# Attention phase: the section-maximum step on the vector engine gets its own place in the static schedule, and the transpose of the maxima is placed after it

A Trainium2 kernel in raw Bass, reviewed for correctness before it was run.

## The reference

~~~python
import numpy as np
import jax
import jax.numpy as jnp
def _softmax(x, axis=-1):
    return jax.nn.softmax(x, axis=axis)
def _gelu(x):
    return jax.nn.gelu(x, approximate=True)
def _silu(x):
    return jax.nn.silu(x)
def _sigmoid(x):
    return jax.nn.sigmoid(x)
def _layernorm(x, axis=-1, eps=1e-05):
    m = jnp.mean(x, axis=axis, keepdims=True)
    v = jnp.var(x, axis=axis, keepdims=True)
    return (x - m) / jnp.sqrt(v + eps)
def _scatter_add(tgt, idx, src, axis=0):
    return tgt.at[idx].add(src)
def _segment_sum(src, seg, n):
    return jax.ops.segment_sum(src, seg, n)
kernel_name = 'mk_macaron_d2_jaxref_r8_86cc9d'
def setup_inputs(seed: int=0):
    np.random.seed(seed)
    _w = jnp.asarray
    def _L0_attn_setup():
        import jax, jax.numpy as jnp
        import numpy as np
        B, S, E, H = (2, 256, 128, 16)
        key = jax.random.key(seed)
        k0, k1, k2 = jax.random.split(key, 3)
        x = jax.random.normal(k0, (B, S, E), jnp.float32)
        w_in = jax.random.normal(k1, (3 * E, E), jnp.float32) / np.sqrt(E)
        b_in = jnp.zeros((3 * E,), jnp.float32)
        w_out = jax.random.normal(k2, (E, E), jnp.float32) / np.sqrt(E)
        b_out = jnp.zeros((E,), jnp.float32)
        return {'x': x, 'w_in': w_in, 'b_in': b_in, 'w_out': w_out, 'b_out': b_out}
    _L0_attn_in = _L0_attn_setup()
    def _L0_ffn_setup():
        import jax, jax.numpy as jnp
        import numpy as np
        DIM = 128
        INTER = 64
        E = 16
        TOPK = 4
        N_GROUPS = 4
        TOPK_GROUPS = 2
        ROUTE_SCALE = 1.0
        INIT_STD = 0.02
        B, S = (2, 128)
        key = jax.random.key(seed)
        ks = jax.random.split(key, 8)
        return {'x': jax.random.normal(ks[0], (B, S, DIM), jnp.float32), 'gate_w': jax.random.normal(ks[1], (E, DIM), jnp.float32) * INIT_STD, 'gate_bias': jnp.zeros((E,), jnp.float32), 'w1': jax.random.normal(ks[2], (E, INTER, DIM), jnp.float32) * INIT_STD, 'w2': jax.random.normal(ks[3], (E, DIM, INTER), jnp.float32) * INIT_STD, 'w3': jax.random.normal(ks[4], (E, INTER, DIM), jnp.float32) * INIT_STD, 'ws1': jax.random.normal(ks[5], (INTER, DIM), jnp.float32) * INIT_STD, 'ws2': jax.random.normal(ks[6], (DIM, INTER), jnp.float32) * INIT_STD, 'ws3': jax.random.normal(ks[7], (INTER, DIM), jnp.float32) * INIT_STD}
    _L0_ffn_in = _L0_ffn_setup()
    def _L1_attn_setup():
        import jax, jax.numpy as jnp
        import numpy as np
        GROUP = 64
        MAX_REL = 32
        def _silu(x):
            return x * jax.nn.sigmoid(x)
        def _ln(x, w, b, eps=1e-05):
            m = x.mean(-1, keepdims=True)
            v = ((x - m) ** 2).mean(-1, keepdims=True)
            return (x - m) / jnp.sqrt(v + eps) * w + b
        def _rope(x):
            n, d = (x.shape[-2], x.shape[-1])
            half = d // 2
            pos = jnp.arange(n, dtype=x.dtype)
            inv_freq = 10000.0 ** (-jnp.arange(half, dtype=x.dtype) / half)
            sinusoid = pos[:, None] * inv_freq[None, :]
            sin, cos = (jnp.sin(sinusoid), jnp.cos(sinusoid))
            x1, x2 = (x[..., :half], x[..., half:])
            return jnp.concatenate([x1 * cos - x2 * sin, x2 * cos + x1 * sin], axis=-1)
        key = jax.random.key(seed)
        ks = jax.random.split(key, 8)
        B, N, D, QK, H = (4, 512, 128, 32, 256)
        s = 0.02
        return {'x': jax.random.normal(ks[0], (B, N, D), dtype=jnp.float32), 'ln1_w': jnp.ones((D,), jnp.float32), 'ln1_b': jnp.zeros((D,), jnp.float32), 'Wqk': jax.random.normal(ks[1], (QK, D), jnp.float32) * s, 'bqk': jnp.zeros((QK,), jnp.float32), 'Wv': jax.random.normal(ks[2], (H, D), jnp.float32) * s, 'bv': jnp.zeros((H,), jnp.float32), 'Wg': jax.random.normal(ks[3], (H, D), jnp.float32) * s, 'bg': jnp.zeros((H,), jnp.float32), 'Wo': jax.random.normal(ks[4], (D, H), jnp.float32) * s, 'bo': jnp.zeros((D,), jnp.float32), 'ln2_w': jnp.ones((D,), jnp.float32), 'ln2_b': jnp.zeros((D,), jnp.float32), 'gamma': jax.random.normal(ks[5], (4, QK), jnp.float32) * 0.02, 'beta': jnp.zeros((4, QK), jnp.float32), 'pos_emb': jax.random.normal(ks[6], (2 * MAX_REL + 1,), jnp.float32)}
    _L1_attn_in = _L1_attn_setup()
    def _L1_ffn_setup():
        import jax, jax.numpy as jnp
        import numpy as np
        from jax import lax
        DIM = 128
        HID = 256
        E = 8
        K = 2
        B, T = (2, 64)
        key = jax.random.key(seed)
        ks = jax.random.split(key, 5)
        scale = 1.0 / np.sqrt(DIM)
        x = jax.random.normal(ks[0], (B, T, DIM), dtype=jnp.float32)
        router_w = jax.random.normal(ks[1], (E, DIM), dtype=jnp.float32) * scale
        w_gate = jax.random.normal(ks[2], (E, HID, DIM), dtype=jnp.float32) * scale
        w_up = jax.random.normal(ks[3], (E, HID, DIM), dtype=jnp.float32) * scale
        w_down = jax.random.normal(ks[4], (E, DIM, HID), dtype=jnp.float32) * (1.0 / np.sqrt(HID))
        return {'x': x, 'router_w': router_w, 'w_gate': w_gate, 'w_up': w_up, 'w_down': w_down}
    _L1_ffn_in = _L1_ffn_setup()
    _d = {'L0_attn_x': _L0_attn_in['x'], 'L0_attn_w_in': _L0_attn_in['w_in'], 'L0_attn_b_in': _L0_attn_in['b_in'], 'L0_attn_w_out': _L0_attn_in['w_out'], 'L0_attn_b_out': _L0_attn_in['b_out'], 'L0_ffn_gate_w': _L0_ffn_in['gate_w'], 'L0_ffn_gate_bias': _L0_ffn_in['gate_bias'], 'L0_ffn_w1': _L0_ffn_in['w1'], 'L0_ffn_w2': _L0_ffn_in['w2'], 'L0_ffn_w3': _L0_ffn_in['w3'], 'L0_ffn_ws1': _L0_ffn_in['ws1'], 'L0_ffn_ws2': _L0_ffn_in['ws2'], 'L0_ffn_ws3': _L0_ffn_in['ws3'], 'L1_attn_ln1_w': _L1_attn_in['ln1_w'], 'L1_attn_ln1_b': _L1_attn_in['ln1_b'], 'L1_attn_Wqk': _L1_attn_in['Wqk'], 'L1_attn_bqk': _L1_attn_in['bqk'], 'L1_attn_Wv': _L1_attn_in['Wv'], 'L1_attn_bv': _L1_attn_in['bv'], 'L1_attn_Wg': _L1_attn_in['Wg'], 'L1_attn_bg': _L1_attn_in['bg'], 'L1_attn_Wo': _L1_attn_in['Wo'], 'L1_attn_bo': _L1_attn_in['bo'], 'L1_attn_ln2_w': _L1_attn_in['ln2_w'], 'L1_attn_ln2_b': _L1_attn_in['ln2_b'], 'L1_attn_gamma': _L1_attn_in['gamma'], 'L1_attn_beta': _L1_attn_in['beta'], 'L1_attn_pos_emb': _L1_attn_in['pos_emb'], 'L1_ffn_router_w': _L1_ffn_in['router_w'], 'L1_ffn_w_gate': _L1_ffn_in['w_gate'], 'L1_ffn_w_up': _L1_ffn_in['w_up'], 'L1_ffn_w_down': _L1_ffn_in['w_down']}
    _x0 = _d['L0_attn_x']
    _d['L0_attn_x'] = jax.random.normal(jax.random.fold_in(jax.random.key(seed), 1), (4, 1024, 128), dtype=_x0.dtype)
    del _x0
    return _d
def reference(L0_attn_x, L0_attn_w_in, L0_attn_b_in, L0_attn_w_out, L0_attn_b_out, L0_ffn_gate_w, L0_ffn_gate_bias, L0_ffn_w1, L0_ffn_w2, L0_ffn_w3, L0_ffn_ws1, L0_ffn_ws2, L0_ffn_ws3, L1_attn_ln1_w, L1_attn_ln1_b, L1_attn_Wqk, L1_attn_bqk, L1_attn_Wv, L1_attn_bv, L1_attn_Wg, L1_attn_bg, L1_attn_Wo, L1_attn_bo, L1_attn_ln2_w, L1_attn_ln2_b, L1_attn_gamma, L1_attn_beta, L1_attn_pos_emb, L1_ffn_router_w, L1_ffn_w_gate, L1_ffn_w_up, L1_ffn_w_down):
    def _L0_attn_ref(x, w_in, b_in, w_out, b_out):
        import jax, jax.numpy as jnp
        import numpy as np
        B, S, E, H = (2, 256, 128, 16)
        bsz, slen, esz = x.shape
        hsz = esz // H
        qkv = x @ w_in.T + b_in
        q, k, v = jnp.split(qkv, 3, axis=-1)
        def to_heads(t):
            return t.reshape(bsz, slen, H, hsz).transpose(0, 2, 1, 3)
        q, k, v = (to_heads(q), to_heads(k), to_heads(v))
        scale = np.float32(1.0 / np.sqrt(hsz))
        scores = jnp.einsum('bhqd,bhkd->bhqk', q * scale, k)
        causal_bias = jnp.where(jnp.tril(jnp.ones((slen, slen), dtype=bool)), 0.0, -jnp.inf).astype(x.dtype)
        scores = scores + causal_bias
        attn = jax.nn.softmax(scores, axis=-1)
        out = jnp.einsum('bhqk,bhkd->bhqd', attn, v)
        out = out.transpose(0, 2, 1, 3).reshape(bsz, slen, esz)
        out = out @ w_out.T + b_out
        out = jnp.where(jnp.isnan(out), jnp.zeros((), out.dtype), out)
        return out
    def _L0_ffn_ref(x, gate_w, gate_bias, w1, w2, w3, ws1, ws2, ws3):
        import jax, jax.numpy as jnp
        import numpy as np
        DIM = 128
        INTER = 64
        E = 16
        TOPK = 4
        N_GROUPS = 4
        TOPK_GROUPS = 2
        ROUTE_SCALE = 1.0
        INIT_STD = 0.02
        B, S = (2, 128)
        Bx, Sx, D = x.shape
        T = Bx * Sx
        xf = x.reshape(T, D)
        scores = jax.nn.sigmoid(xf @ gate_w.T)
        original_scores = scores
        s = scores + gate_bias
        sg = s.reshape(T, N_GROUPS, E // N_GROUPS)
        group_scores = sg.max(axis=-1)
        _, gidx = jax.lax.top_k(group_scores, TOPK_GROUPS)
        keep = jnp.zeros((T, N_GROUPS), bool).at[jnp.arange(T)[:, None], gidx].set(True)
        s_masked = jnp.where(keep[:, :, None], sg, -jnp.inf).reshape(T, E)
        _, idx = jax.lax.top_k(s_masked, TOPK)
        weights = jnp.take_along_axis(original_scores, idx, axis=1) * ROUTE_SCALE
        comb = jnp.zeros((T, E), x.dtype).at[jnp.arange(T)[:, None], idx].add(weights)
        h1 = jnp.einsum('td,eid->tei', xf, w1)
        h3 = jnp.einsum('td,eid->tei', xf, w3)
        h = jax.nn.silu(h1) * h3
        y = jnp.einsum('tei,edi,te->td', h, w2, comb)
        z = jax.nn.silu(xf @ ws1.T) * (xf @ ws3.T) @ ws2.T
        return (y + z).reshape(Bx, Sx, D)
    def _L1_attn_ref(x, ln1_w, ln1_b, Wqk, bqk, Wv, bv, Wg, bg, Wo, bo, ln2_w, ln2_b, gamma, beta, pos_emb):
        import jax, jax.numpy as jnp
        import numpy as np
        GROUP = 64
        MAX_REL = 32
        def _silu(x):
            return x * jax.nn.sigmoid(x)
        def _ln(x, w, b, eps=1e-05):
            m = x.mean(-1, keepdims=True)
            v = ((x - m) ** 2).mean(-1, keepdims=True)
            return (x - m) / jnp.sqrt(v + eps) * w + b
        def _rope(x):
            n, d = (x.shape[-2], x.shape[-1])
            half = d // 2
            pos = jnp.arange(n, dtype=x.dtype)
            inv_freq = 10000.0 ** (-jnp.arange(half, dtype=x.dtype) / half)
            sinusoid = pos[:, None] * inv_freq[None, :]
            sin, cos = (jnp.sin(sinusoid), jnp.cos(sinusoid))
            x1, x2 = (x[..., :half], x[..., half:])
            return jnp.concatenate([x1 * cos - x2 * sin, x2 * cos + x1 * sin], axis=-1)
        b, n, d = x.shape
        G = GROUP
        x = _ln(x, ln1_w, ln1_b)
        qk = _silu(x @ Wqk.T + bqk)
        v = _silu(x @ Wv.T + bv)
        heads = qk[..., None, :] * gamma + beta
        quad_q, lin_q, quad_k, lin_k = (heads[..., i, :] for i in range(4))
        quad_q, lin_q, quad_k, lin_k = map(_rope, (quad_q, lin_q, quad_k, lin_k))
        g = n // G
        rs = lambda t: t.reshape(b, g, G, t.shape[-1])
        qq, lq, qkk, lk, vg = map(rs, (quad_q, lin_q, quad_k, lin_k, v))
        idx = jnp.arange(G)
        dist = jnp.clip(jnp.abs(idx[:, None] - idx[None, :]), 0, MAX_REL)
        bias = pos_emb[dist]
        quad_att = jnp.einsum('bgid,bgjd->bgij', qq, qkk) / G + bias
        attn = jax.nn.relu(quad_att) ** 2
        quad_out = jnp.einsum('bgij,bgje->bgie', attn, vg)
        lin_kv = jnp.einsum('bgnd,bgne->bde', lk, vg) / n
        lin_out = jnp.einsum('bgnd,bde->bgne', lq, lin_kv)
        qo = quad_out.reshape(b, n, -1)
        lo = lin_out.reshape(b, n, -1)
        gate = _silu(x @ Wg.T + bg)
        out = gate * (qo + lo)
        out = out @ Wo.T + bo
        return _ln(out, ln2_w, ln2_b)
    def _L1_ffn_ref(x, router_w, w_gate, w_up, w_down):
        import jax, jax.numpy as jnp
        import numpy as np
        from jax import lax
        DIM = 128
        HID = 256
        E = 8
        K = 2
        B, T = (2, 64)
        Bb, Tt, D = x.shape
        N = Bb * Tt
        xf = x.reshape(N, D)
        logits = xf @ router_w.T
        routing = jax.nn.softmax(logits, axis=-1)
        top_w, top_i = lax.top_k(routing, K)
        top_w = top_w / jnp.sum(top_w, axis=-1, keepdims=True)
        combine = jnp.zeros((N, E), dtype=x.dtype)
        combine = combine.at[jnp.arange(N)[:, None], top_i].add(top_w)
        g = jnp.einsum('nd,ehd->neh', xf, w_gate)
        u = jnp.einsum('nd,ehd->neh', xf, w_up)
        h = jax.nn.silu(g) * u
        y = jnp.einsum('neh,edh->ned', h, w_down)
        out = jnp.einsum('ned,ne->nd', y, combine)
        return out.reshape(Bb, Tt, D)
    x = L0_attn_x
    x = x + 0.5 * _L0_ffn_ref(_layernorm(x, axis=-1), L0_ffn_gate_w, L0_ffn_gate_bias, L0_ffn_w1, L0_ffn_w2, L0_ffn_w3, L0_ffn_ws1, L0_ffn_ws2, L0_ffn_ws3)
    x = x + _L0_attn_ref(_layernorm(x, axis=-1), L0_attn_w_in, L0_attn_b_in, L0_attn_w_out, L0_attn_b_out)
    x = x + 0.5 * _L0_ffn_ref(_layernorm(x, axis=-1), L0_ffn_gate_w, L0_ffn_gate_bias, L0_ffn_w1, L0_ffn_w2, L0_ffn_w3, L0_ffn_ws1, L0_ffn_ws2, L0_ffn_ws3)
    x = x + 0.5 * _L1_ffn_ref(_layernorm(x, axis=-1), L1_ffn_router_w, L1_ffn_w_gate, L1_ffn_w_up, L1_ffn_w_down)
    x = x + _L1_attn_ref(_layernorm(x, axis=-1), L1_attn_ln1_w, L1_attn_ln1_b, L1_attn_Wqk, L1_attn_bqk, L1_attn_Wv, L1_attn_bv, L1_attn_Wg, L1_attn_bg, L1_attn_Wo, L1_attn_bo, L1_attn_ln2_w, L1_attn_ln2_b, L1_attn_gamma, L1_attn_beta, L1_attn_pos_emb)
    x = x + 0.5 * _L1_ffn_ref(_layernorm(x, axis=-1), L1_ffn_router_w, L1_ffn_w_gate, L1_ffn_w_up, L1_ffn_w_down)
    return x
_drawn_inputs = setup_inputs
def setup_inputs(seed=0):
    import zlib
    import numpy as np
    out = dict(_drawn_inputs(seed))
    spreads = {'L0_attn_b_in': (0.0, 0.1),
     'L0_attn_b_out': (0.0, 0.1),
     'L0_ffn_gate_bias': (0.0, 0.784),
     'L1_attn_ln1_w': (1.0, 0.2),
     'L1_attn_ln1_b': (0.0, 0.1),
     'L1_attn_bqk': (0.0, 2.0),
     'L1_attn_bv': (0.0, 0.1),
     'L1_attn_bg': (0.0, 0.1),
     'L1_attn_bo': (0.0, 0.1),
     'L1_attn_ln2_w': (1.0, 0.2),
     'L1_attn_ln2_b': (0.0, 0.1),
     'L1_attn_beta': (0.0, 2.0)}
    factors = {'L0_ffn_gate_w': 7.155,
     'L0_ffn_w1': 5.444,
     'L0_ffn_w2': 5.276,
     'L0_ffn_w3': 5.523,
     'L0_ffn_ws1': 6.043,
     'L0_ffn_ws2': 6.331,
     'L0_ffn_ws3': 6.026,
     'L1_attn_Wqk': 46.904,
     'L1_attn_gamma': 43.523}
    for name, (base, spread) in spreads.items():
        noise = np.random.default_rng([zlib.crc32(name.encode()), seed]).standard_normal(out[name].shape)
        drawn = base * np.exp(spread * noise) if base else spread * noise
        out[name] = jnp.asarray(drawn.astype(out[name].dtype))
    for name, factor in factors.items():
        out[name] = (out[name] * factor).astype(out[name].dtype)
    return out
~~~

## The kernel before

This version deadlocked:

~~~text
DeadlockException: Deadlock detected!
simulate(): machine quiescent with 54 timeline(s) still parked — deadlock:
  core 0 I-22611: parked on DeviceAcquire { device: Engine { engine: Activation, component: WAIT_STAGE }, role: OTHER, parts: DeviceParts { mask: 65535, mode: 0 } }
  core 0 I-2928: parked on DeviceAcquire { device: Engine { engine: PE, component: WAIT_STAGE }, role: OTHER, parts: DeviceParts { mask: 65535, mode: 0 } }
  core 0 I-2928: parked on SemWait { wait: SyncWait { sync_type: semaphore, id: 158, ant_name: Some("att_neg_steps"), wait_mode: sem_ge_imm, wait_value: Some(3), wait_reg: None }, receive_overhead_ns: 29 }
  core 0 I-2930: parked on DeviceAcquire { device: Engine { engine: PE, component: WAIT_STAGE }, role: OTHER, parts: DeviceParts { mask: 65535, mode: 0 } }
  core 0 I-2931: parked on DeviceAcquire { device: Engine { engine: PE, component: WAIT_STAGE }, role: OTHER, parts: DeviceParts { mask: 65535, mode: 0 } }
  core 0 I-2933: parked on DeviceAcquire { device: Engine { engine: PE, component: WAIT_STAGE }, role: OTHER, parts: DeviceParts { mask: 65535, mode: 0 } }
  core 0 I-2934: parked on DeviceAcquire { device: Engine { engine: PE, component: WAIT_STAGE }, role: OTHER, parts: DeviceParts { mask: 65535, mode: 0 } }
  core 0 I-2936: parked on DeviceAcquire { device: Engine { engine: PE, component: WAIT_STAGE }, role: OTHER, parts: DeviceParts { mask: 65535, mode: 0 } }
[cut]
~~~

Parts that the change does not touch are left out, as marked.

~~~python
from contextlib import ExitStack
import numpy as np
import concourse.bass as bass
from concourse import mybir
F32 = mybir.dt.float32
F32R = mybir.dt.float32r
BF16 = mybir.dt.bfloat16
ALU = mybir.AluOpType
ACT = mybir.ActivationFunctionType
AX = mybir.AxisListType
P = 128
D = 128
B, S = 4, 1024
T = B * S
NT = T // P
G = 512
NG = T // G
TG = G // P
EPS = 1e-5
E0, I0 = 16, 64
C0 = (E0 + 2) * I0 // P
E1, I1 = 8, 256
C1 = E1 * I1 // P
H, DH = 16, 8
HG = 4
SPAN = 64
QK, HV = 32, 256
NPOS = 33
PAD = -2e30
OUT = -1e30
TAKEN = -3e30
# ... lines 32 to 39 left out
def constants():
    lay, n = pack_layout()
    c = np.zeros((P, n), np.float32)
    def put(name):
        a, b = lay[name]
        return c[:, a:b]
    put("ident")[:] = np.eye(P)
    s0, s1 = put("sel0"), put("sel1")
    for m in range(C0 * P):
        e = m // I0
# ... lines 50 to 53 left out
    i = np.arange(P)
    put("causal")[:] = np.where(i[None, :] > i[:, None], OUT, 0)
    put("causalT")[:] = np.where(i[:, None] > i[None, :], OUT, 0)
    r = i % 32
    qlow, klow = (r >= 8) & (r < 16), (r >= 16) & (r < 24)
    put("qlow")[:, 0], put("klow")[:, 0] = qlow, klow
    put("kone")[:, 0] = (r >= 24) & (r < 26)
    put("qsign")[:, 0], put("ksign")[:, 0] = 1 - 2 * qlow, 1 - 2 * klow
    same = (i[:, None] // SPAN) == (i[None, :] // SPAN)
    put("dist")[:] = np.where(same, np.minimum(np.abs(i[:, None] - i[None, :]), NPOS - 1), -1)
    put("outside")[:] = np.where(same, 0, OUT)
    put("dval")[:] = np.arange(NPOS)
    half = QK // 2
    inv = (np.float32(10000.0) ** (-np.arange(half, dtype=np.float32) / np.float32(half))).astype(np.float32)
    ang = np.arange(S, dtype=np.float32)[None, :] * inv[:, None]
    put("cos")[:] = np.tile(np.cos(ang), (P // half, 1))
    put("sin")[:] = np.tile(np.concatenate([-np.sin(ang), np.sin(ang)]), (P // QK, 1))
# ... lines 71 to 75 left out
def phase_setup(nc, k, a, layer):
    first = layer == 0
    NC, NSEL = (C0, C0) if first else (C1, E1)
    lay, npack = pack_layout()
    with ExitStack() as ctx:
        def sb(name, shape, dt=F32):
            return ctx.enter_context(nc.sbuf_tensor(f"{name}{layer}", shape, dt))
        def sem(name):
            return ctx.enter_context(nc.semaphore(name))
# ... lines 85 to 88 left out
        def sem(name):
            return ctx.enter_context(nc.semaphore(f"setup{layer}_{name}"))
# ... lines 91 to 97 left out
        N = len(jobs)
# ... lines 99 to 167 left out
def phase_moe(nc, k, tag, layer, turn_no):
    first = layer == 0
    NC = C0 if first else C1
    NE = E0 if first else E1
    gate_h, gate_l, up_h, up_l, down_h, down_l, sel = k.wgh, k.wgl, k.wuh, k.wul, k.wdh, k.wdl, k.sel
    PER = 1 if first else I1 // P
# ... lines 174 to 178 left out
    with ExitStack() as ctx:
        def sem(name):
            if name not in k.moe_sems:
                k.moe_sems[name] = k.for_layer(nc.semaphore(f"moe{layer}_{name}"))
            return k.moe_sems[name]
        def sb(name, shape, dt=F32):
            return ctx.enter_context(nc.sbuf_tensor(f"{tag}_{name}", shape, dt))
# ... lines 186 to 212 left out
        ROUTE = 12 if first else 8
        if first:
            slot = dict(stats=0, aggr=0, rstd=0, norm=1, turn=2, xh=2, xl=2, logit=3, lout=3, lturn=4,
                        r1=4, r2=5, r3=6, r4=7, cturn=8, yout=2, yturn=6, y=7)
        else:
            slot = dict(stats=0, aggr=0, rstd=0, norm=2, turn=3, xh=3, xl=3, logit=5, lout=5, lturn=7,
                        r1=7, r2=9, r3=11, r4=13, cturn=14, yout=2, yturn=9, y=10)
        block = ctx.enter_context(nc.Block())
# ... lines 221 to 405 left out
        def _(dve):
            def stats(g, q):
                for t in range(TG):
                    ins = dve.bn_stats(st[:, t, :], k.x[:, bass.ds(rows(g) + t * P, P)])
# ... lines 410 to 433 left out
            def top(g, width, dst):
                pause(dve, k)
                for t in range(TG):
                    ins = dve.max(dst[:, t, :], width[:, t, :])
                return ins
            def r1(g, q):
                count[0] = 0
                if first:
# ... lines 442 to 445 left out
                    step(dve.tensor_reduce(gext[:, :, 0:4], ext[:, :, 0:NE].rearrange("p t (g e) -> p t g e", e=4),
                                           AX.X, ALU.max), g)
                else:
                    dve.wait_ge(logits_turned, g + 1)
# ... lines 450 to 507 left out
                if not (isinstance(num, int) and num < 2):
                    dve.wait_ge(low_cut, num - 1)
                dve.tensor_tensor(hid[:, n, :], scl[:, n, :], up_ps[:, n, :], ALU.mult).then_inc(hidden, 1)
            def body(g, q, more):
                real = not (isinstance(g, int) and g < g0)
                for c in range(NC):
                    if real and slot["y"] == c and not (isinstance(g, int) and g == g0):
                        add(g - 1)
                    if real:
                        scale(g, q, c)
                        hide(g, q, c)
                    if more:
                        for s, f in (("stats", stats), ("aggr", aggr), ("norm", norm), ("xl", xl), ("r1", r1),
                                     ("r2", r2), ("r3", r3), ("r4", r4)):
                            if slot[s] == c:
                                f(g + 1, 1 - q)
            dve.memset(ext[:], PAD)
            dve.memset(gext[:], PAD)
            dve.memset(cstack[:], 0.0).then_inc(stack_cleared, 1)
            dve.wait_ge(stack_cleared, turn_no + 1)
            if first:
                dve.memset(cstack[:, :, E0:E0 + 1], 1.0)
            body(g0 - 1, 1, True)
            body(g0, 0, True)
            body(g0 + 1, 1, True)
            with dve.Fori(1, NG // 2 - 1) as i:
                body(g0 + 2 * i, 0, True)
                body(g0 + 2 * i + 1, 1, True)
            body(g0 + NG - 2, 0, True)
            body(g0 + NG - 1, 1, False)
            add(g0 + NG - 1)
def phase_attention(nc, k, a):
    NB = S // P
    HALF = S // G
    SECTIONS = B * H // HG
    SCALE = float(np.float32(1.0 / np.sqrt(DH)))
    UNITS = [(qg, kb) for qg in range(HALF) for kb in range(TG * (qg + 1))]
    NU = len(UNITS)
    DIAG = [u for u, (qg, kb) in enumerate(UNITS) if kb >= TG * qg]
    NPROB = 4
    VH = DH + 1
    MAXB = (((3, 0),), ((4, 0),), ((5, 0),), ((6, 0),), ((7, 0),), ((7, 1),),
            ((0, 0), (2, 0)), ((4, 1), (6, 1)), ((1, 0), (5, 1)))
    MAXTO = (slice(20, 21), slice(8, 9), slice(25, 26), slice(15, 16), slice(28, 29), slice(29, 30),
             slice(3, 7), slice(11, 15), slice(16, 25, 8))
    PARTS = (1, 1, 1, 1, 1, 1, 4, 4, 2)
    def width_of(t, c):
        return min(G, (t + 1) * P - c * G)
    def columns(u):
        qg, kb = UNITS[u]
        return G - max(0, kb - TG * qg) * P
    def order():
        weight = [columns(u) + P for u in range(NU)]
        begin = [sum(weight[:u]) / sum(weight) for u in range(NU)]
        def at(unit):
            return unit // NU + begin[unit % NU]
        timed = []
        def put(t, *entry):
            timed.append((t, len(timed), entry))
        for n in range(SECTIONS):
            b, hg = n // HG, n % HG
            if hg == 0:
                put(n - 2.5, "stats", b)
                put(n - 2.25, "norm", b)
                for h in range(HALF):
                    put(n - 2.0 + 0.02 * h, "ln", b, h)
                    put(n - 1.93 + 0.02 * h, "vt", b, h)
                    put(n - 1.86 + 0.02 * h, "vtok", b, h)
            for w in range(2):
                for h in range(HALF):
                    put(n - 1.75 + 0.06 * w + 0.03 * h, "proj", n, w, h)
                    put(n - 1.74 + 0.06 * w + 0.03 * h, "stack", n, w, h)
            for i in range(len(MAXB)):
                for j in range(HG):
                    put(n - 1.25 + (i * HG + j) / (len(MAXB) * HG), "max", n, j, i)
            put(n - 0.22, "maxt", n)
            for u in range(NU):
                g = n * NU + u
                for pair in range(2):
                    put(at(g) + pair * weight[u] / sum(weight) / 2, "score", n, u, pair)
                if u in DIAG:
                    put(at(g) + weight[u] / sum(weight) / 2, "mask", n, u)
                put(at(g + 2) + 0.001, "pv", n, u)
            for qg in range(HALF):
                last = n * NU + TG * (qg + 1) * (qg + 2) // 2 - 1
                put(at(last + 2) + 0.002, "oevac", n, qg)
                put(at(last + 4) + 0.002, "ot", n, qg)
            if hg == HG - 1:
                for h in range(HALF):
                    put(n + 1.35 + 0.05 * h, "ont", b, h)
                    put(n + 1.5 + 0.05 * h, "wo", b, h)
        return [entry for _, _, entry in sorted(timed)]
    ORDER = order()
    SMALL = ("ln", "vt", "vtok", "proj", "max", "maxt", "ot", "ont", "wo")
    RING = 3
    SLOT = {}
    for entry in ORDER:
        if entry[0] in SMALL:
            SLOT[entry] = len(SLOT)
    with ExitStack() as ctx:
        def sb(name, shape, dt=F32):
            return ctx.enter_context(nc.sbuf_tensor(f"att_{name}", shape, dt))
        def sem(name):
            return ctx.enter_context(nc.semaphore(f"att_{name}"))
        w_raw = sb("w_raw", [P, 4, D])
        wqk_h, wqk_l = sb("wqk_h", [P, 2, H * 32], F32R), sb("wqk_l", [P, 2, H * 32], F32R)
        wv_h, wv_l = sb("wv_h", [P, P], F32R), sb("wv_l", [P, P], F32R)
        wo_t = sb("wo_t", [P, P])
        b_stack, bqk = sb("b_stack", [2 * HG, P]), sb("bqk", [P, 2, HG])
        bv, bo = sb("bv", [P, 1]), sb("bo", [P, D])
        ident_b, causal_b = sb("ident_b", [P, P], BF16), sb("causal_b", [P, P], BF16)
        st, mv, veps, rstd = sb("st", [P, NB, 6]), sb("mv", [P, NB, 2]), sb("veps", [P, NB]), sb("rstd", [P, NB])
        xn = sb("xn", [P, NB, D])
        xn_h, xn_l = sb("xn_h", [P, S], F32R), sb("xn_l", [P, S], F32R)
        raw, signed, lowpart = sb("raw", [P, 2, S]), sb("signed", [P, 2, G], F32R), sb("lowpart", [P, 2, G])
        q_st, k_st = sb("q_st", [P, HG, S], F32R), sb("k_st", [P, HG, S], F32R)
        v_t, v_aug = sb("v_t", [P, S]), sb("v_aug", [P, 2, NB, H * VH + 32 - VH])
        mx, nm, mst = sb("mx", [P, HG, 4 * NB]), sb("nm", [P, HG * NB]), sb("mst", [P, 2 * HG * NB])
        m_t = sb("m_t", [2 * HG * NB, P])
        probs = sb("probs", [P, NPROB, HG, G])
        o_sb, rec, o_tok = sb("o_sb", [P, HALF, G]), sb("rec", [P, TG, HG, 1]), sb("o_tok", [P, NB, D])
        on_t = sb("on_t", [P, S])
        y, ypos = sb("y", [P, TG, D]), sb("ypos", [P, TG, D])
        score_ps = k.banks[:, 0:4, :].rearrange("p (n h) c -> p n h c", h=2)
        ring, o_ps = k.banks[:, 4:4 + RING, :], k.banks[:, 7, :]
        w_in, turned, high_done, zeroed = (sem(s) for s in ("w_in", "turned", "high_done", "zeroed"))
        with nc.Block() as block:
            @block.sync
            def _(sp):
                sp.dma_start(w_raw[:, 0:3, :], a["L0_attn_w_in"].rearrange("(w r) d -> r w d", r=P)).then_inc(w_in, 16)
                sp.dma_start(w_raw[:, 3, :], a["L0_attn_w_out"]).then_inc(w_in, 16)
                sp.dma_start(bv[:], a["L0_attn_b_in"][2 * D:3 * D].rearrange("(n o) -> n o", o=1)).then_inc(w_in, 16)
                sp.dma_start(bo[:], a["L0_attn_b_out"].partition_broadcast(P)).then_inc(w_in, 16)
                sp.wait_ge(zeroed, 1)
                for r in range(3):
                    sp.dma_start(b_stack[:].rearrange("p (j c) -> p j c", c=32)[:, :, r * DH:(r + 1) * DH],
                                 a["L0_attn_b_in"][0:2 * D].rearrange("(g j d) -> g j d", j=HG, d=DH)).then_inc(w_in, 16)
            @block.tensor
            def _(pe):
                pe.wait_ge(w_in, 16 * 7)
                pe.transpose(ring[:, 1, 0:2 * HG], b_stack[:], k.ident[0:2 * HG, 0:2 * HG])
                for w in range(4):
                    mm = pe.transpose(ring[:, 0, w * P:(w + 1) * P], w_raw[:, w, :], k.ident)
                mm.then_inc(turned, 1)
            @block.gpsimd
            def _(pool):
                pool.memset(b_stack[:], 0.0).then_inc(zeroed, 1)
                pool.memset(wqk_h[:].bitcast(F32), 0.0)
                pool.memset(wqk_l[:].bitcast(F32), 0.0).then_inc(zeroed, 1)
                pool.memset(v_aug[:], 0.0).then_inc(zeroed, 1)
                pool.memset(mx[:], -3e38)
# ... lines 659 to 708 left out
        def unit_of(n, u):
            return n * NU + u
        def walk(parts):
            for kind, *at in ORDER:
                if kind in parts:
# ... lines 714 to 716 left out
        def _(pe):
            def ln(b, h):
                bank, full = fill(pe, "ln", b, h)
                if h == 0:
                    pe.wait_ge(norm_done, b + 1)
# ... lines 722 to 729 left out
            def vt(b, h):
                bank, full = fill(pe, "vt", b, h)
                drained(pe, "ln", b, h)
                three(bank, full, wv_h[:], wv_l[:], h)
            def vtok(b, h):
# ... lines 735 to 739 left out
            def proj(n, w, h):
                bank, full = fill(pe, "proj", n, w, h)
                ws = slice(n % HG * P, (n % HG + 1) * P)
                three(bank, full, wqk_h[:, w, ws], wqk_l[:, w, ws], h)
            def peak(n, j, i):
                bank, full = fill(pe, "max", n, j, i)
                if i == 0 and j == 0:
                    pe.wait_ge(stacked, 4 * (n + 1))
# ... lines 748 to 758 left out
                mm.then_inc(full, 1)
            def maxt(n):
                bank, full = fill(pe, "maxt", n)
                pe.wait_ge(neg_steps, 3 * n + 3)
                pe.transpose(bank[0:2 * HG * NB, 0:P], mst[:], k.ident).then_inc(full, 1)
# ... lines 764 to 776 left out
            def pv(n, u):
# ... lines 778 to 794 left out
                mm.then_inc(attended, 1)
            def ot(n, qg):
                bank, full = fill(pe, "ot", n, qg)
                pe.wait_ge(o_copied, HALF * n + qg + 1)
                for t in range(TG):
                    mm = pe.transpose(bank[:, t * P:(t + 1) * P], o_sb[:, qg, t * P:(t + 1) * P], k.ident)
                mm.then_inc(full, 1)
            def ont(b, h):
                bank, full = fill(pe, "ont", b, h)
                drained(pe, "ot", b * HG + HG - 1, h)
                for t in range(TG):
                    mm = pe.transpose(bank[:, t * P:(t + 1) * P], o_tok[:, h * TG + t, :], k.ident)
                mm.then_inc(full, 1)
            def wo(b, h):
                bank, full = fill(pe, "wo", b, h)
                drained(pe, "ont", b, h)
                for t in range(TG):
                    mm = pe.matmul(bank[:, t * P:(t + 1) * P], on_t[:, (h * TG + t) * P:(h * TG + t + 1) * P], wo_t[:],
                                   start=True, stop=True, skip_group_check=True)
                mm.then_inc(full, 1)
            walk(dict(ln=ln, vt=vt, vtok=vtok, proj=proj, max=peak, maxt=maxt, score=score, pv=pv, ot=ot, ont=ont,
                      wo=wo))
        @block.scalar
        def _(act):
            def ln(b, h):
                bank, _ = content(act, "ln", b, h)
                act.activation(xn_h[:, h * G:(h + 1) * G], bank, ACT.Copy).then_inc(xh_done, 1)
            def vt(b, h):
# ... lines 823 to 831 left out
            def proj(n, w, h):
# ... lines 833 to 835 left out
                act.activation(raw[:, w, h * G:(h + 1) * G], bank, ACT.Identity,
                               bias=bqk[:, w, n % HG:n % HG + 1]).then_inc(empty, 1)
            def maxt(n):
                bank, empty = content(act, "maxt", n)
                if n > 0:
                    act.wait_ge(max_in, 32 * n)
# ... lines 842 to 850 left out
            def oevac(n, qg):
                act.wait_ge(attended, unit_of(n, (TG, NU)[qg]))
                if n > 0:
                    drained(act, "ot", n - 1, qg)
                act.activation(o_sb[:, qg, :], o_ps, ACT.Copy).then_inc(o_copied, 1)
            def ont(b, h):
                bank, empty = content(act, "ont", b, h)
                if b > 0:
                    drained(act, "wo", b - 1, h)
                act.activation(on_t[:, h * G:(h + 1) * G], bank, ACT.Copy).then_inc(empty, 1)
            walk(dict(ln=ln, vt=vt, vtok=vtok, proj=proj, maxt=maxt, score=score, oevac=oevac, ont=ont))
        @block.gpsimd
        def _(pool):
            def norm(b):
                pool.wait_ge(eps_done, b + 1)
                pool.tensor_tensor(rstd[:], veps[:], k.neghalf[:, 0:NB], ALU.pow).then_inc(rstd_done, 1)
                pool.wait_ge(rstd_done, b + 1)
                if b > 0:
                    drained(pool, "ln", b - 1, HALF - 1)
                for t in range(NB):
                    ins = pool.tensor_scalar(xn[:, t, :], k.x[:, b * S + t * P:b * S + (t + 1) * P], mv[:, t, 0:1],
                                             rstd[:, t:t + 1], ALU.subtract, ALU.mult)
                ins.then_inc(norm_done, 1)
            def stack(n, w, h):
                step = 4 * n + 2 * w + h
                cut = slice(h * G, (h + 1) * G)
                drained(pool, "proj", n, w, h)
                if step >= 2:
                    pool.wait_ge(stacked, step - 1)
                pool.tensor_scalar(signed[:, h, :], raw[:, w, cut], k.const(("qsign", "ksign")[w]), None, ALU.mult)\
                    .then_inc(signed_done, 1)
                pool.tensor_scalar(lowpart[:, h, :], raw[:, w, cut], k.const(("qlow", "klow")[w]), None, ALU.mult)\
                    .then_inc(signed_done, 1)
                pool.wait_ge(signed_done, 2 * step + 2)
                if n >= HG:
                    pool.wait_ge(scored, 2 * unit_of(n - HG + 1, 0))
                pool.tensor_tensor((q_st, k_st)[w][:, n % HG, cut], lowpart[:, h, :], signed[:, h, :].bitcast(F32),
                                   ALU.add).then_inc(stacked, 1)
            def mask(n, u):
                unit = unit_of(n, u)
                pool.wait_ge(exped, 2 * unit + 2)
                now = probs[:, unit % NPROB, :, 0:P]
                pool.affine_select(now, now, pattern=[[0, HG], [1, P]], base=0, channel_multiplier=-1,
                                   compare_op=ALU.is_ge, fill=0.0).then_inc(masked, 1)
            def wo(b, h):
                step = b * HALF + h
                xs = k.x[:, b * S + h * G:b * S + (h + 1) * G]
                pool.wait_ge(y_steps, 2 * step + 2)
                pool.tensor_tensor(xs, xs, ypos[:].rearrange("p t d -> p (t d)"), ALU.add).then_inc(x_added, 1)
            walk(dict(norm=norm, stack=stack, mask=mask, wo=wo))
        @block.sync
        def _(sp):
            def maxt(n):
                drained(sp, "maxt", n)
                for part in range(2):
                    r = part * HG * NB
                    sp.dma_start(q_st[24 + part:P:32, n % HG, :].bitcast(F32), m_t[r:r + HG * NB, :])\
                      .then_inc(max_in, 16)
            walk(dict(maxt=maxt))
            sp.wait_ge(max_in, 32 * SECTIONS)
        @block.vector
        def _(dve):
            def stats(b):
                if b > 0:
                    dve.wait_ge(norm_done, b)
                for t in range(NB):
                    ins = dve.bn_stats(st[:, t, :], k.x[:, b * S + t * P:b * S + (t + 1) * P])
                ins.then_inc(stats_done, 1)
                dve.wait_ge(stats_done, b + 1)
                pause(dve, k)
                for t in range(NB):
                    ins = dve.bn_aggr(mv[:, t, :], st[:, t, :])
                ins.then_inc(aggr_done, 1)
                dve.wait_ge(aggr_done, b + 1)
                dve.tensor_scalar(veps[:], mv[:, :, 1], EPS, None, ALU.add).then_inc(eps_done, 1)
            def ln(b, h):
                bank, empty = content(dve, "ln", b, h)
                dve.wait_ge(xh_done, HALF * b + h + 1)
                dve.tensor_tensor(xn_l[:, h * G:(h + 1) * G], bank, xn_h[:, h * G:(h + 1) * G].bitcast(F32),
                                  ALU.subtract).then_inc(empty, 1)
            def peak(n, j, i):
                bank, empty = content(dve, "max", n, j, i)
                if n > 0 and i == 0 and j == 0:
                    dve.wait_ge(neg_steps, 3 * n - 2)
                dve.tensor_reduce(mx[:, j, MAXTO[i]], bank.rearrange("p (n c) -> p n c", n=PARTS[i]), AX.X, ALU.max)\
                   .then_inc(empty, 1)
            def maxt(n):
                for j in range(HG):
                    drained(dve, "max", n, j, len(MAXB) - 1)
                dve.tensor_reduce(nm[:].rearrange("p (j q o) -> p j o q", q=NB // 2, o=2),
                                  mx[:].rearrange("p j (o q s) -> p j o q s", o=2, s=4), AX.X, ALU.max, negate=True)\
                   .then_inc(neg_steps, 1)
                dve.wait_ge(neg_steps, 3 * n + 1)
                if n > 0:
                    drained(dve, "maxt", n - 1)
                dve.tensor_copy(mst[:, 0:HG * NB].bitcast(F32R), nm[:]).then_inc(neg_steps, 1)
                dve.wait_ge(neg_steps, 3 * n + 2)
                dve.tensor_tensor(mst[:, HG * NB:2 * HG * NB].bitcast(F32R), nm[:], mst[:, 0:HG * NB], ALU.subtract)\
                   .then_inc(neg_steps, 1)
            def ot(n, qg):
                bank, empty = content(dve, "ot", n, qg)
                b, hg = n // HG, n % HG
                o = bank.rearrange("p (t j d) -> p t j d", j=HG, d=32)
                dve.reciprocal(rec[:], o[:, :, :, DH:VH]).then_inc(rec_done, 1)
                dve.wait_ge(rec_done, HALF * n + qg + 1)
                if b > 0 and hg == 0:
                    drained(dve, "ont", b - 1, qg)
                dst = o_tok[:, qg * TG:(qg + 1) * TG, hg * 32:hg * 32 + 32].rearrange("p t (j d) -> p t j d", d=DH)
                dve.tensor_tensor(dst, o[:, :, :, 0:DH], rec[:].broadcast_to([P, TG, HG, DH]), ALU.mult)\
                   .then_inc(empty, 1)
            def wo(b, h):
                bank, empty = content(dve, "wo", b, h)
                step = b * HALF + h
                dve.tensor_tensor(y[:], bank.rearrange("p (t d) -> p t d", d=D),
                                  bo[:].unsqueeze(1).broadcast_to([P, TG, D]), ALU.add).then_inc(empty, 1)
                drained(dve, "wo", b, h)
                if step > 0:
                    dve.wait_ge(x_added, step)
                dve.tensor_scalar(ypos[:], y[:], 0.0, None, ALU.max).then_inc(y_steps, 1)
                dve.wait_ge(y_steps, 2 * step + 1)
                dve.scalar_tensor_tensor(ypos[:], y[:], 0.0, ypos[:], ALU.min, ALU.add).then_inc(y_steps, 1)
                dve.wait_ge(y_steps, 2 * step + 2)
            walk(dict(stats=stats, ln=ln, max=peak, maxt=maxt, ot=ot, wo=wo))
def phase_gated(nc, k, a):
    NB = S // P
    HALF = S // G
    EC = HV // P
    NBANK = 7
    BLOCKS = ((0, 0, 0), (0, 32, 1), (1, 0, 2), (1, 64, 3))
    FIRST = [(kind, r, 0) for r in range(2) for kind in ("stats", "norm")]
    BODY = [("ln", 0, h) for h in range(HALF)]
    BODY += [("proj", v, h) for h in range(HALF) for v in range(4)] + [("stats", 0, 1)]
    BODY += [("v", 0, t) for t in range(NB // 2)]
    BODY += [("gate", c, h) for c in range(EC) for h in range(HALF)]
    BODY += [("ktok", 0, h) for h in range(HALF)] + [("norm", 0, 1)] + [("att", 0, h) for h in range(HALF)]
    BODY += [("kv", 0, 0), ("stats", 1, 1)]
    BODY += [("out", c, 0) for c in range(EC)] + [("norm", 1, 1)] + [("out", c, 1) for c in range(EC)]
    BODY += [("y", 0, h) for h in range(HALF)] + [("tail", 0, 0)]
    SHARED = ("ln", "proj", "v", "gate", "ktok", "att", "out", "y")
    NBODY = sum(e[0] in SHARED for e in BODY)
    assert NBODY % NBANK == 0
    with ExitStack() as ctx:
        def sb(name, shape, dt=F32):
            return ctx.enter_context(nc.sbuf_tensor(f"gau_{name}", shape, dt))
        def sem(name):
            return ctx.enter_context(nc.semaphore(f"gau_{name}"))
        lay, _ = pack_layout()
        wqk_raw, wv_raw, wg_raw, wo_raw = (sb("wqk_raw", [P, P]), sb("wv_raw", [P, EC, P]), sb("wg_raw", [P, EC, P]),
                                           sb("wo_raw", [P, HV]))
        wqk_h, wqk_l = sb("wqk_h", [P, 4, P], F32R), sb("wqk_l", [P, 4, P], F32R)
        wv_h, wv_l = sb("wv_h", [P, HV], F32R), sb("wv_l", [P, HV], F32R)
        wg_h, wg_l = sb("wg_h", [P, HV], F32R), sb("wg_l", [P, HV], F32R)
        wo_t = sb("wo_t", [P, HV])
        par = sb("par", [P, 4, 3])
        ln1w, ln1b, bg = sb("ln1w", [P, 1]), sb("ln1b", [P, 1]), sb("bg", [P, EC])
        bv_raw, bv_row, ones = sb("bv_raw", [1, HV]), sb("bv_row", [P, HV], F32R), sb("ones", [P, P], F32R)
        bo, ln2w, ln2b = sb("bo", [P, D]), sb("ln2w", [P, D]), sb("ln2b", [P, D])
        pos, dval = sb("pos", [P, NPOS]), sb("dval", [P, NPOS])
        rel, bias, picked = sb("rel", [P, P]), sb("bias", [P, P]), sb("picked", [P, P, NPOS])
        cos, sin = sb("cos", [P, S]), sb("sin", [P, S])
        st, mv, veps, rstd = sb("st", [P, NB, 6]), sb("mv", [P, NB, 2]), sb("veps", [P, NB]), sb("rstd", [P, NB])
        xn, xn2 = sb("xn", [P, NB, D]), sb("xn2", [P, NB, D])
        xt = sb("xt", [P, 2, G])
        x_h, x_l = sb("x_h", [P, S], F32R), sb("x_l", [P, S], F32R)
        act_s, head, turned_s = sb("act_s", [P, 2, G]), sb("head", [P, 2, G]), sb("turned_s", [P, 2, G])
        stack = sb("stack", [P, 2, S])
        v_tok, gate = sb("v_tok", [P, NB, HV]), sb("gate", [P, EC, S])
        k_tok, kv = sb("k_tok", [P, NB, P]), sb("kv", [P, HV])
        att_s, att = sb("att_s", [P, 2, G]), sb("att", [P, 2, G])
        mixed = sb("mixed", [P, 2, EC, G])
        y, yn = sb("y", [P, 2, TG, D]), sb("yn", [P, 2, TG, D])
        st2, mv2, veps2, rstd2 = (sb("st2", [P, 2, TG, 6]), sb("mv2", [P, 2, TG, 2]), sb("veps2", [P, 2, TG]),
                                  sb("rstd2", [P, 2, TG]))
        flag = sb("flag", [P, 16])
        shared, kv_ps = k.banks[:, 0:NBANK, :], k.banks[:, NBANK, 0:HV]
        w_in, p_in, zeroed, turned, high_done, rel_steps = (sem(s) for s in
            ("w_in", "p_in", "zeroed", "turned", "high_done", "rel_steps"))
        params = ("L1_attn_bqk", "L1_attn_gamma", "L1_attn_beta")
        half = QK // 2
        with nc.Block() as block:
            @block.sync
            def _(sp):
                sp.wait_ge(zeroed, 1)
                sp.dma_start(wqk_raw[0:QK, :], a["L1_attn_Wqk"]).then_inc(w_in, 16)
                sp.dma_start(wv_raw[:], a["L1_attn_Wv"].rearrange("(c p) d -> p c d", p=P)).then_inc(w_in, 16)
                sp.dma_start(wg_raw[:], a["L1_attn_Wg"].rearrange("(c p) d -> p c d", p=P)).then_inc(w_in, 16)
                sp.dma_start(wo_raw[:], a["L1_attn_Wo"]).then_inc(w_in, 16)
                sp.dma_start(bv_raw[:], a["L1_attn_bv"].rearrange("(o n) -> o n", o=1)).then_inc(w_in, 16)
                for c in range(EC):
                    sp.dma_start(bg[:, c:c + 1], a["L1_attn_bg"][c * P:(c + 1) * P].rearrange("(n o) -> n o", o=1))\
                      .then_inc(w_in, 16)
                sp.dma_start(ln1w[:], a["L1_attn_ln1_w"].rearrange("(n o) -> n o", o=1)).then_inc(w_in, 16)
                sp.dma_start(ln1b[:], a["L1_attn_ln1_b"].rearrange("(n o) -> n o", o=1)).then_inc(w_in, 16)
                sp.dma_start(bo[:], a["L1_attn_bo"].partition_broadcast(P)).then_inc(w_in, 16)
                sp.dma_start(ln2w[:], a["L1_attn_ln2_w"].partition_broadcast(P)).then_inc(w_in, 16)
                sp.dma_start(ln2b[:], a["L1_attn_ln2_b"].partition_broadcast(P)).then_inc(w_in, 16)
                sp.dma_start(pos[:], a["L1_attn_pos_emb"][0:NPOS].partition_broadcast(P)).then_inc(w_in, 16)
                sp.dma_start(cos[:], a["consts"][:, slice(*lay["cos"])]).then_inc(w_in, 16)
# ... lines 1049 to 1126 left out
        LN = 4
        ROT = 5
        YS = 8
        def walk(eng, parts):
            def run(entries, b):
                use = 0
# ... lines 1133 to 1138 left out
            with eng.Fori(0, B - 1) as b:
                run(BODY, b)
            run([e for e in BODY if e[0] not in ("stats", "norm")], B - 1)
        def use_of(b, use):
            return use % NBANK, use // NBANK + b * (NBODY // NBANK)
# ... lines 1144 to 1156 left out
        def _(pe):
            def ln(b, _, h, use):
                bank, full = fill(pe, b, use)
                pe.wait_ge(ln_steps, 2 * LN * (b + 1))
# ... lines 1161 to 1216 left out
            def ys(b, _, h, use):
# ... lines 1218 to 1225 left out
                mm.then_inc(full, 1)
            walk(pe, dict(ln=ln, proj=proj, v=val, gate=gates, ktok=ktok, att=attn, kv=kvs, out=out, y=ys))
        @block.scalar
        def _(act):
            def ln(b, _, h, use):
                bank, empty = content(act, b, use)
                act.activation(xt[:, h, :], bank, ACT.Identity, bias=ln1b[:, 0:1], scale=ln1w[:, 0:1])\
# ... lines 1233 to 1253 left out
            act.activation(kv[0:1, 0:1], k.const("qlow")[0:1, :], ACT.Copy).then_inc(kv_out, 1)
            walk(act, dict(ln=ln, proj=proj, v=val, gate=gates, ktok=ktok, kv=kvs))
        @block.gpsimd
        def _(pool):
# ... lines 1258 to 1261 left out
            def tail(b, _, __, use):
                pool.wait_ge(y_steps, b * YS + 3)
                pool.tensor_tensor(rstd2[:], veps2[:], k.neghalf[:, 0:NB].rearrange("p (h t) -> p h t", t=TG), ALU.pow).then_inc(rstd2_done, 1)
            walk(pool, dict(norm=norm, tail=tail))
        @block.vector
        def _(dve):
            def src(b, r, t):
                return k.x[:, bass.ds(b * S + t * P, P)] if r == 0 else xn[:, t, :]
            def stats(b, r, ahead, use):
                n = 2 * (b + ahead) + r
                for t in range(NB):
# ... lines 1273 to 1281 left out
            def norm(b, r, ahead, use):
# ... lines 1283 to 1288 left out
                dve.wait_ge(ln_steps, n * LN + 4)
            def ln(b, _, h, use):
                dve.wait_ge(x_h_done, HALF * b + h + 1)
                dve.tensor_tensor(x_l[:, h * G:(h + 1) * G], xt[:, h, :], x_h[:, h * G:(h + 1) * G].bitcast(F32),
# ... lines 1293 to 1309 left out
            def attn(b, _, h, use):
# ... lines 1311 to 1315 left out
                was_read(dve, b, use)
                dve.scalar_tensor_tensor(att[:, h, :], att_s[:, h, :], 0.0, att_s[:, h, :], ALU.max, ALU.mult)\
                   .then_inc(att_steps, 2)
            def out(b, c, h, use):
# ... lines 1320 to 1359 left out
            dve.tensor_copy(flag[:, 2 + NBANK:3 + NBANK], k.ident[:, 0:1]).then_inc(rot, ROT)
            walk(dve, dict(stats=stats, norm=norm, ln=ln, proj=proj, att=attn, out=out, y=ys, tail=tail))
def phase_store(nc, k, out):
    with ExitStack() as ctx:
        stored = ctx.enter_context(nc.semaphore("stored"))
# ... lines 1365 to 1370 left out
def build(nc, a, out, phases=("ffn0a", "att", "ffn0b", "ffn1a", "gau", "ffn1b")):
    k = Core()
    lay, npack = pack_layout()
    with ExitStack() as ctx:
        def sb(name, shape, dt=F32):
            return ctx.enter_context(nc.sbuf_tensor(name, shape, dt))
# ... lines 1377 to 1383 left out
        k.banks = ctx.enter_context(nc.psum_tensor("banks", [P, 8, 512], F32))
        k.unread = sb("unread", [P, 1])
        for layer in range(2):
            with ExitStack() as own:
                NC, NSEL = (C0, C0) if layer == 0 else (C1, E1)
                def ws(name, n, dt=F32R):
                    return own.enter_context(nc.sbuf_tensor(f"{name}{layer}", [P, n * P], dt))
# ... lines 1391 to 1405 left out
_INS = ['L0_attn_x', 'L0_attn_w_in', 'L0_attn_b_in', 'L0_attn_w_out', 'L0_attn_b_out', 'L0_ffn_gate_w',
# ... lines 1407 to 1410 left out
def kernel(**inputs):
# ... lines 1412 to 1417 left out
    for name in _INS + ["consts"]:
        x = constants() if name == "consts" else _np.ascontiguousarray(inputs[name])
        arrays[f"in_{name}_dram"] = x
        args[name] = nc.dram_tensor(f"in_{name}_dram", x.shape, _mybir.dt.from_np(x.dtype), kind="ExternalInput").ap()
    out = nc.dram_tensor("out_0_dram", (B, S, D), _mybir.dt.float32, kind="ExternalOutput").ap()
# ... lines 1423 to 1426 left out
~~~

## The change

Each section's row maxima are collected in the single buffer `mx`, negated, split into a rounded part and a remainder, transposed and sent by DMA into spare rows of `q_st`. The vector engine's share becomes its own schedule entry, "neg", at n - 0.251. That puts it after the last "max" entry of section n and before the first of section n + 1, which reuses `mx`. The tensor, scalar and sync work stays under "maxt", moved to n - 0.19 so that it trails the vector work.

~~~diff
--- before.py
+++ after.py
@@ -579,9 +579,10 @@
                     put(n - 1.74 + 0.06 * w + 0.03 * h, "stack", n, w, h)
             for i in range(len(MAXB)):
                 for j in range(HG):
                     put(n - 1.25 + (i * HG + j) / (len(MAXB) * HG), "max", n, j, i)
-            put(n - 0.22, "maxt", n)
+            put(n - 0.251, "neg", n)
+            put(n - 0.19, "maxt", n)
             for u in range(NU):
                 g = n * NU + u
                 for pair in range(2):
                     put(at(g) + pair * weight[u] / sum(weight) / 2, "score", n, u, pair)
@@ -933,9 +934,9 @@
                 if n > 0 and i == 0 and j == 0:
                     dve.wait_ge(neg_steps, 3 * n - 2)
                 dve.tensor_reduce(mx[:, j, MAXTO[i]], bank.rearrange("p (n c) -> p n c", n=PARTS[i]), AX.X, ALU.max)\
                    .then_inc(empty, 1)
-            def maxt(n):
+            def neg(n):
                 for j in range(HG):
                     drained(dve, "max", n, j, len(MAXB) - 1)
                 dve.tensor_reduce(nm[:].rearrange("p (j q o) -> p j o q", q=NB // 2, o=2),
                                   mx[:].rearrange("p j (o q s) -> p j o q s", o=2, s=4), AX.X, ALU.max, negate=True)\
@@ -969,9 +970,9 @@
                 dve.tensor_scalar(ypos[:], y[:], 0.0, None, ALU.max).then_inc(y_steps, 1)
                 dve.wait_ge(y_steps, 2 * step + 1)
                 dve.scalar_tensor_tensor(ypos[:], y[:], 0.0, ypos[:], ALU.min, ALU.add).then_inc(y_steps, 1)
                 dve.wait_ge(y_steps, 2 * step + 2)
-            walk(dict(stats=stats, ln=ln, max=peak, maxt=maxt, ot=ot, wo=wo))
+            walk(dict(stats=stats, ln=ln, max=peak, neg=neg, ot=ot, wo=wo))
 def phase_gated(nc, k, a):
     NB = S // P
     HALF = S // G
     EC = HV // P
~~~

## The check

The check is the build for the chip, then a run in the instruction-level simulator with its race detector on. The run must end, and the outputs must be finite and agree with the reference within bounds. The ways it can end:

A. it passes
B. a data race: two accesses to the same memory (SBUF, PSUM or DRAM) that nothing orders, a PSUM bank conflict among them
C. a semaphore race: a wait that different increments can meet, or an increment or clear that is not ordered with a wait and can change what the wait sees
D. deadlock or hang: instructions wait on each other for ever, whether the build finds the cycle, the simulator stops, or the run times out
E. NaN or inf turns up in an output or on the way
F. wrong values: finite, but they differ from the reference by more than the check allows
G. a read of memory that was never written or still holds another tile's data, or an access out of bounds
H. the build refuses the kernel: no space, an operand or instruction that the hardware rules do not allow, or a check of the builder such as low-precision accumulation
I. the chip stops the program with an error

## The review, before the run

**The old stop.** PE was parked on `neg_steps` >= 3, which is `maxt(0)`. On the vector engine ("max",1,0,0) stood at -0.25 and `maxt(0)` at -0.22. `peak(1,0,0)` waits `neg_steps` >= 3*1-2 = 1, an increment that only the later entry gives.

In the new order the last max of n is at n-1.25+35/36 = n-0.278. Then come neg(n) at n-0.251 and max(n+1,0,0) at n-0.25. That cycle is gone.

**Buffers and counts around the change**
- `neg_steps`: three increments per section, all from the vector engine. The waits 3n+1, 3n+2, 3n+3 and 3(n+1)-2 all match. Safe.
- `mx`: neg(n) waits for the last four maxima through `drained`. These are consecutive ring uses, so all three banks are covered. `peak(n+1,0,0)` waits for the reduce. Safe.
- `nm`: the old reader is ordered. PE waits 3n in `maxt(n-1)` before it fills the later maxima of n, and the vector engine waits for those fills. Safe.
- `mst`: rewritten only after `drained(dve, "maxt", n - 1)`. Safe.
- `m_t` and rows 24/25 of `q_st`: ACT waits `max_in` >= 32*n before overwriting `m_t`. The DMA follows the drain of `maxt(n)`, hence all max matmuls of n. Safe.
- "neg" is not in `SMALL`, so it takes no ring slot. `SLOT[("maxt", n)]` still exists. Shapes, dtypes and the `MAXTO` columns are unchanged.

**Other waits of the schedule**
- ot(4b,0) at 4b+0.606 needs ont(b-1,0) at 4b+0.35. ont(b,1) at 4b+4.40 needs ot(4b+3,1) at 4b+4.25.
- oevac comes 0.001 after the last pv of its half. stack(n) needs scores of n-4. Each points backwards.

**Least trusted place: "vtok" on the ring of three banks.** PE fills it and it is in `SMALL`, but the vector `walk` does not list it. Pool cannot read PSUM.

The old report shows PE well past batch 0's vtok, so somebody drains it. The vector and pool handlers are fully shown. The likely place is in ACT's nine lines left out after `def vt(b, h)`. If the wait is inside `vt(b, h)`, ACT waits there for a PE entry that stands later in `ORDER`.

Batch 0 is harmless. Its ring order is ln0, ln1, vt0, vt1, vtok0, vtok1, so vtok0 reuses ln1's bank.

Batch 1 (n = 4) is different, because section 3's maxima are interleaved:
- vt0 2.07 (slot s)
- max k=12 2.083 (s+1)
- vt1 2.09 (s+2)
- max k=13 2.111 (s+3)
- max k=14 2.139 (s+4)
- vtok0 2.14 (s+5)

With `RING = 3`, vtok0 needs the bank of vt1. If ACT's vt(1,0) drains vt0 and then waits for vtok0, it never reaches vt(1,1), which would drain vt1. PE then waits for ACT and ACT for PE.

The old run stopped in section 0 and could not show this. If the hidden body drains both vt halves before touching vtok, the cycle disappears: vtok1 would wait only on max k=13, which the vector engine drains.

**Remaining doubts.** Most of section 1 and everything after it is unexercised by the failed run, including the two `v_aug` halves, reuse of `raw` after section 1, and `pv`/`score` waits in hidden lines. Numerics look sound: the diagonal keeps every maximum finite, and the maximum is carried as a rounded part plus remainder.

Chances: A 33%, B 8%, C 3%, D 46%, E 2%, F 5%, G 1%, H 1%, I 1%.

Forecast: D

## The result

The version failed with a data race.

~~~text
RaceCondition: Single-core race (core 0)
WRITE(att_rec) without proper synchronization with prior op READ(att_rec) which is DVE instruction #1320, but this WRITE is only synchronized with DVE instructions through #1319.
Prior Instruction I-11264 : DVE TensorTensor wait:S[att_rec_done]>=30 out=[dt.float32@att_o_tok_set+576:[[1024, 128], [128, 4], [1, 32]]] in=[dt.float32@banks_set+2560:[[4096, 128], [32, 16], [1, 8]], dt.float32@att_rec_set:[[16, 128], [1, 16], [0, 8]]] op=AluOpType.mult  update:S[att_emptied1]++1
Current Instruction I-11266 : DVE Reciprocal wait:S[att_filled2]>=241 out=[dt.float32@att_rec_set:[[16, 128], [1, 16]]] in=[dt.float32@banks_set+3080:[[4096, 128], [32, 16]]]  update:S[att_rec_done]++1
~~~

## The repair

A later version passed the same check. Against the failing version:

~~~diff
--- before.py
+++ after.py
@@ -620,19 +620,19 @@
         st, mv, veps, rstd = sb("st", [P, NB, 6]), sb("mv", [P, NB, 2]), sb("veps", [P, NB]), sb("rstd", [P, NB])
         xn = sb("xn", [P, NB, D])
         xn_h, xn_l = sb("xn_h", [P, S], F32R), sb("xn_l", [P, S], F32R)
         raw, signed, lowpart = sb("raw", [P, 2, S]), sb("signed", [P, 2, G], F32R), sb("lowpart", [P, 2, G])
         q_st, k_st = sb("q_st", [P, HG, S], F32R), sb("k_st", [P, HG, S], F32R)
         v_t, v_aug = sb("v_t", [P, S]), sb("v_aug", [P, 2, NB, H * VH + 32 - VH])
         mx, nm, mst = sb("mx", [P, HG, 4 * NB]), sb("nm", [P, HG * NB]), sb("mst", [P, 2 * HG * NB])
         m_t = sb("m_t", [2 * HG * NB, P])
         probs = sb("probs", [P, NPROB, HG, G])
-        o_sb, rec, o_tok = sb("o_sb", [P, HALF, G]), sb("rec", [P, TG, HG, 1]), sb("o_tok", [P, NB, D])
+        o_sb, rec, o_tok = sb("o_sb", [P, HALF, G]), sb("rec", [P, HALF, TG, HG, 1]), sb("o_tok", [P, NB, D])
         on_t = sb("on_t", [P, S])
         y, ypos = sb("y", [P, TG, D]), sb("ypos", [P, TG, D])
         score_ps = k.banks[:, 0:4, :].rearrange("p (n h) c -> p n h c", h=2)
         ring, o_ps = k.banks[:, 4:4 + RING, :], k.banks[:, 7, :]
         w_in, turned, high_done, zeroed = (sem(s) for s in ("w_in", "turned", "high_done", "zeroed"))
         with nc.Block() as block:
             @block.sync
             def _(sp):
                 sp.dma_start(w_raw[:, 0:3, :], a["L0_attn_w_in"].rearrange("(w r) d -> r w d", r=P)).then_inc(w_in, 16)
@@ -946,24 +946,24 @@
                     drained(dve, "maxt", n - 1)
                 dve.tensor_copy(mst[:, 0:HG * NB].bitcast(F32R), nm[:]).then_inc(neg_steps, 1)
                 dve.wait_ge(neg_steps, 3 * n + 2)
                 dve.tensor_tensor(mst[:, HG * NB:2 * HG * NB].bitcast(F32R), nm[:], mst[:, 0:HG * NB], ALU.subtract)\
                    .then_inc(neg_steps, 1)
             def ot(n, qg):
                 bank, empty = content(dve, "ot", n, qg)
                 b, hg = n // HG, n % HG
                 o = bank.rearrange("p (t j d) -> p t j d", j=HG, d=32)
-                dve.reciprocal(rec[:], o[:, :, :, DH:VH]).then_inc(rec_done, 1)
+                dve.reciprocal(rec[:, qg], o[:, :, :, DH:VH]).then_inc(rec_done, 1)
                 dve.wait_ge(rec_done, HALF * n + qg + 1)
                 if b > 0 and hg == 0:
                     drained(dve, "ont", b - 1, qg)
                 dst = o_tok[:, qg * TG:(qg + 1) * TG, hg * 32:hg * 32 + 32].rearrange("p t (j d) -> p t j d", d=DH)
-                dve.tensor_tensor(dst, o[:, :, :, 0:DH], rec[:].broadcast_to([P, TG, HG, DH]), ALU.mult)\
+                dve.tensor_tensor(dst, o[:, :, :, 0:DH], rec[:, qg].broadcast_to([P, TG, HG, DH]), ALU.mult)\
                    .then_inc(empty, 1)
             def wo(b, h):
                 bank, empty = content(dve, "wo", b, h)
                 step = b * HALF + h
                 dve.tensor_tensor(y[:], bank.rearrange("p (t d) -> p t d", d=D),
                                   bo[:].unsqueeze(1).broadcast_to([P, TG, D]), ALU.add).then_inc(empty, 1)
                 drained(dve, "wo", b, h)
                 if step > 0:
                     dve.wait_ge(x_added, step)
~~~

## Which parts matter

Each of these was run through the same check:

- only the part of the repair at lines 629 to 629 (from `o_sb, rec, o_tok = sb("o_sb", [P, HALF, G]), sb("rec", [P, TG, HG, 1])`) of the failing version: was refused by the build ("AssertionError: reciprocal free size mismatch: AP[0] has 32 elements per partition, AP[1] has 16 elements per partition /   line 912, in phase_attention: @block.vector /   line 974, in _: walk(dict(stats=stats, ln=ln, max=peak, neg=neg, ot=ot, wo=wo))")
- only the part of the repair at lines 955 to 955 (from `dve.reciprocal(rec[:], o[:, :, :, DH:VH]).then_inc(rec_done, 1)`) of the failing version: was refused by the build ("AssertionError: reciprocal free size mismatch: AP[0] has 4 elements per partition, AP[1] has 16 elements per partition /   line 912, in phase_attention: @block.vector /   line 974, in _: walk(dict(stats=stats, ln=ln, max=peak, neg=neg, ot=ot, wo=wo))")
- only the part of the repair at lines 960 to 960 (from `dve.tensor_tensor(dst, o[:, :, :, 0:DH], rec[:].broadcast_to([P, TG, H`) of the failing version: failed with a data race, as before
- the repair without its part at lines 629 to 629 (from `o_sb, rec, o_tok = sb("o_sb", [P, HALF, G]), sb("rec", [P, TG, HG, 1])`) of the failing version: was refused by the build ("AssertionError: reciprocal free size mismatch: AP[0] has 4 elements per partition, AP[1] has 16 elements per partition /   line 912, in phase_attention: @block.vector /   line 974, in _: walk(dict(stats=stats, ln=ln, max=peak, neg=neg, ot=ot, wo=wo))")
- the repair without its part at lines 955 to 955 (from `dve.reciprocal(rec[:], o[:, :, :, DH:VH]).then_inc(rec_done, 1)`) of the failing version: was refused by the build ("AssertionError: reciprocal free size mismatch: AP[0] has 32 elements per partition, AP[1] has 16 elements per partition /   line 912, in phase_attention: @block.vector /   line 974, in _: walk(dict(stats=stats, ln=ln, max=peak, neg=neg, ot=ot, wo=wo))")
- the repair without its part at lines 960 to 960 (from `dve.tensor_tensor(dst, o[:, :, :, 0:DH], rec[:].broadcast_to([P, TG, H`) of the failing version: was refused by the build ("ValueError: Cannot broadcast to fewer dimensions /   line 912, in phase_attention: @block.vector /   line 974, in _: walk(dict(stats=stats, ln=ln, max=peak, neg=neg, ot=ot, wo=wo))")

## Why

**The fault.** `ot(n, qg)` uses one buffer, `rec`, on every trip:

- `dve.reciprocal(rec[:], o[:, :, :, DH:VH]).then_inc(rec_done, 1)` writes it.
- `dve.tensor_tensor(dst, o[:, :, :, 0:DH], rec[:].broadcast_to([P, TG, HG, DH]), ALU.mult)` reads it.

The wait on `rec_done` orders the read after its own write. No line is there to order the next trip's write after this read. The read increments only the ring bank's `empty`, and the next `ot` waits on the `filled` count of its own bank.

**Which trips.** The reader waits `rec_done` >= 30 = HALF*n+qg+1, so n = 14 and qg = 1. Its output offset agrees: 576 = 512 (qg = 1) + 64 (hg = 2). It uses offset 2560, which is bank 5 or ring bank 1, and increments `att_emptied1`.

The writer reads offset 3080 = 6*512 + 8, ring bank 2, and waits `att_filled2` >= 241. `SMALL` has 4*10 + 16*43 = 728 ring entries. Five come after ot(15,0): ot(15,1), two ont and two wo. So ot(15,0) is entry 722 = 3*240 + 2, which gives that bank and that count. ot(14,1) is entry 721. The two are neighbours in the ring.

**Why there first.** ot(n-1,1) stands at n+0.252 and ot(n,0) at n+0.606. For n = 14, `max` entries k = 19 to 30 of section 15 lie between them. The third ring entry after ot(13,1) uses its bank again. PE fills that bank only after it is emptied, and the vector engine then waits for the fill. That orders the old read by accident of the schedule.

For n = 15 there is no section 16, so no ring entry and no vector-engine entry of `ORDER` lies between. The detector has the vector engine ordered through #1319, and the reader is #1320. By the `rec_done` wait, #1319 should be the reciprocal of ot(14,1). What I-11265 is, the report does not say.

**Relation to the change.** The diff touches none of these lines. Moving "neg" ahead of the next section's first max removed the deadlock that had stopped the run at `maxt(0)`. The run then reached this older fault in section 15.

**The repair.** `rec` gains a HALF dimension, and both instructions use `rec[:, qg]`. The write of one half now has the other half's `ot` between it and the last reader. ot(15,1) follows ot(15,0), whose multiply waited for `rec_done` >= 31. That increment comes from a reciprocal issued after the multiply of ot(14,1), so the wait covers that multiply.

In the same way ot(15,0) is covered by the wait for 30 inside ot(14,1). This holds as long as the two halves alternate, whatever other work the schedule puts between them. This argument rests on in-order completion of the vector queue, which the detector's "through #1319" also appears to assume.

**The parts.** The three lines are one edit of shape and index.

- The allocation alone and the reciprocal alone are refused for size mismatch.
- The multiply alone still races, since the reciprocal still writes the whole of `rec`.
- Leaving out any one of the three is refused by the build.

No run separates them further.

**Not settled.** ot(15,0) to ot(15,1) has the same pattern in the failing version, but the run stopped before it (not run). The bodies of `fill`, `content` and `drained` are left out, so the ring chain is inferred from their use and from the matching counts.

## On a chip

Nothing shown measures a same-engine write after read. The Trainium skill's page "VectorE: DVE Perf Modes" measures stale values for an unsynchronised read after write, and says the next op waits for the pipe to empty, but that one that is not held starts earlier. Harm here looks unlikely, because on an in-order queue the multiply should read its inputs ahead of the later write, but no page states this and it is not settled.

## The review in hindsight

The review forecast D and gave B 8%. The step that went wrong is the scope of "Buffers and counts around the change". It covers `mx`, `nm`, `mst`, `m_t` and rows of `q_st`, and never lists `rec`. The handler `ot` is printed in full, yet it was examined only for cycles: "ot(4b,0) at 4b+0.606 needs ont(b-1,0) at 4b+0.35".

The review did say that most of section 1 and everything after it was unexercised. It then named `v_aug`, `raw` and hidden waits as the doubts, instead of checking single buffers in visible handlers.

One question would have shown the fault: which wait stands before `dve.reciprocal(rec[:], ...)` and covers the previous trip's multiply? None written in `ot` does for ot(15,0); on other trips, entries between the two trips could give that order. The review's own method of placing `max` entries by time, applied at n = 15 where no later maxima exist, leaves ot(14,1) and ot(15,0) adjacent in the ring with no shared bank.

Its argument that the old cycle is gone was right, since the run reached section 15. The vtok cycle it trusted least did not occur. That doubt rested on a body that is left out, and passed over the printed scalar `walk`, which lists `vtok=vtok`.

## What to carry to other kernels

When a change removes a deadlock, later trips may run for the first time, so check each reused buffer in untouched handlers as well. For a scratch buffer written and read by one engine, find the wait that orders the next write after the last read. If that order comes only through other work sharing a ring, test the last trips, where that other work has run out. With one copy per alternating trip, check that the trips do alternate and that a wait between two uses of a copy covers the old read.
